# A change to a kernel

A Trainium2 kernel in Tile. Each change is traced through the code before it is run; then its result is given, and at the end why.

## The inputs

From the reference program:

~~~python
kernel_name = 'mk_gnn_ffn_d4_gnn_r16_f6a6ba'
~~~

The reference program's inputs, by name, type and shape:

~~~text
x: float32 [3125, 256]
src: int32 [50000]
dst: int32 [50000]
edge_weight: float32 [50000]
L0_ffn_Wg: float32 [256, 8]
L0_ffn_bg: float32 [8]
L0_ffn_bias: float32 [8]
L0_ffn_W1: float32 [8, 256, 512]
L0_ffn_b1: float32 [8, 512]
L0_ffn_W2: float32 [8, 512, 256]
L0_ffn_b2: float32 [8, 256]
L1_gnn_W1: float32 [256, 256]
L1_gnn_att_src1: float32 [1, 4, 64]
L1_gnn_att_dst1: float32 [1, 4, 64]
L1_gnn_b1: float32 [256]
L1_gnn_W2: float32 [256, 256]
L1_gnn_att_src2: float32 [1, 4, 64]
L1_gnn_att_dst2: float32 [1, 4, 64]
L1_gnn_b2: float32 [256]
L1_ffn_router_w: float32 [8, 256]
L1_ffn_w1: float32 [8, 256, 256]
L1_ffn_b1: float32 [8, 256]
L1_ffn_w2: float32 [8, 256, 256]
L1_ffn_b2: float32 [8, 256]
L2_gnn_W: float32 [256, 256]
L2_gnn_b: float32 [256]
L2_gnn_W1: float32 [256, 256]
L2_gnn_b1: float32 [256]
L2_gnn_W2: float32 [256, 256]
L2_gnn_b2: float32 [256]
L2_ffn_W_gat: float32 [256, 16]
L2_ffn_att_src: float32 [4, 4]
L2_ffn_att_dst: float32 [4, 4]
L2_ffn_b_gat: float32 [16]
L2_ffn_ln_gamma: float32 [16]
L2_ffn_ln_beta: float32 [16]
L2_ffn_W1: float32 [4, 256, 512]
L2_ffn_b1: float32 [4, 512]
L2_ffn_W2: float32 [4, 512, 256]
L2_ffn_b2: float32 [4, 256]
L2_ffn_edge_index: int32 [2, 65536]
L3_gnn_W1_l: float32 [256, 256]
L3_gnn_b1: float32 [256]
L3_gnn_W1_r: float32 [256, 256]
L3_gnn_W2_l: float32 [256, 256]
L3_gnn_b2: float32 [256]
L3_gnn_W2_r: float32 [256, 256]
L3_ffn_Wg: float32 [256, 8]
L3_ffn_bg: float32 [8]
L3_ffn_W1: float32 [8, 256, 1024]
L3_ffn_b1: float32 [8, 1024]
L3_ffn_W2: float32 [8, 1024, 256]
L3_ffn_b2: float32 [8, 256]
~~~

## The kernel

This version passes the check below. Parts that the changes do not touch are left out, as marked.

~~~python
from contextlib import ExitStack, nullcontext
import concourse.bass as bass
import concourse.tile as tile
from concourse import mybir
from concourse._compat import with_exitstack
from concourse.masks import make_identity, make_upper_triangular
F32 = mybir.dt.float32
BF16 = mybir.dt.bfloat16
I32 = mybir.dt.int32
AF = mybir.ActivationFunctionType
OP = mybir.AluOpType
AX = mybir.AxisListType
PSUM = bass.MemoryType.PSUM
DRAM = bass.MemoryType.DRAM
P = 128
N = 3125
T = 25
NP = T * P
D = 256
DC = D // P
EPS = 1e-5
BIG = 1e30
NOWHERE = float((1 << 23) + (1 << 22))
GR = 4
TG = 5
CH = 256
# ... lines 27 to 32 stand in the diff
    def __init__(self, ctx, tc, a):
        self.ctx, self.tc, self.nc, self.a = ctx, tc, tc.nc, a
        self.turn = 0
        self.const = ctx.enter_context(tc.tile_pool(name="const", bufs=1))
        self.dram = ctx.enter_context(tc.tile_pool(name="dram", bufs=1, space=DRAM))
        nc = self.nc
        self.ident = self.const.tile([P, P], F32, name="ident")
        make_identity(nc, self.ident)
        self.iota = self.const.tile([P, P], F32, name="iota")
        nc.gpsimd.iota(self.iota, pattern=[[1, P]], base=0, channel_multiplier=0,
                       allow_small_or_imprecise_dtypes=True)
        self.pcol = self.const.tile([P, 1], F32, name="pcol")
        nc.gpsimd.iota(self.pcol, pattern=[[1, 1]], base=0, channel_multiplier=1,
                       allow_small_or_imprecise_dtypes=True)
        self.ones = self.const.tile([P, P], F32, name="ones")
        nc.vector.memset(self.ones, 1.0)
        self.before = self.const.tile([P, P], F32, name="before")
        make_upper_triangular(nc, self.before, val=1.0, diag=False)
        self.zero = self.const.tile([P, D + GR], F32, name="zero")
        nc.vector.memset(self.zero, 0.0)
        self.X = self.const.tile([P, T, D], F32, name="X")
        self.real = self.const.tile([P, 1], F32, name="real")
        nc.vector.tensor_scalar(self.real, self.pcol, float(N - (T - 1) * P), None, op0=OP.is_lt)
        self.far = self.const.tile([P, 1], F32, name="far")
        nc.vector.tensor_scalar(self.far, self.real, -1e6, 1e6, op0=OP.mult, op1=OP.add)
        self.regions = self.dram.tile([8 * RC, D], F32, name="regions")
        v = self.regions.rearrange("(q p r) d -> q p r d", p=P, r=8)
        for q in range(v.shape[0]):
            nc.scalar.dma_start(v[q], self.zero[:, None, 0:D].to_broadcast([P, 8, D]))
    def copy(self, out, in_):
        self.turn += 1
        if self.turn % 2:
            self.nc.vector.tensor_copy(out, in_)
        else:
            self.nc.scalar.copy(out, in_)
    def row(self, pool, src, n, name):
        t = pool.tile([P, n], F32, name=name)
        self.nc.sync.dma_start(t, src.partition_broadcast(P))
        return t
# ... lines 72 to 90 left out
    def layernorm(self, out):
        with self.tc.tile_pool(name="ln", bufs=2) as pool:
            for g in range(0, T, TG):
                self.norm_group(pool, out[:, g:g + TG, :], g)
    def norm_group(self, pool, o, g):
        nc, G = self.nc, TG
        x = self.X[:, g:g + G, :]
        m = pool.tile([P, G], F32, name="ln_m")
        nc.vector.tensor_reduce(m, x, AX.X, OP.add)
        nc.vector.tensor_scalar_mul(m, m, 1.0 / D)
        nc.vector.tensor_tensor(o, x, m[:, :, None].to_broadcast([P, G, D]), OP.subtract)
        sq = pool.tile([P, G, D], F32, name="ln_sq")
        nc.scalar.activation(sq, o, AF.Square)
        v = pool.tile([P, G], F32, name="ln_v")
        nc.vector.tensor_reduce(v, sq, AX.X, OP.add)
        nc.vector.tensor_scalar(v, v, 1.0 / D, EPS, op0=OP.mult, op1=OP.add)
        r = pool.tile([P, G], F32, name="ln_r")
        self.rsqrt(pool, r, v)
        nc.vector.tensor_tensor(o, o, r[:, :, None].to_broadcast([P, G, D]), OP.mult)
    def transposed(self, out, src):
        nc = self.nc
        with self.tc.tile_pool(name="tr", bufs=2, space=PSUM) as pool:
# ... lines 113 to 117 left out
    def load_edges(self, pool, src, E, C, dtype, fill, name):
        nc = self.nc
        t = pool.tile([P, C], dtype, name=name)
        full = E // C
        if full < P:
            nc.vector.memset(t, fill)
        nc.sync.dma_start(t[:full, :], src[0:full * C].rearrange("(p c) -> p c", c=C))
        if E > full * C:
            nc.sync.dma_start(t[full:full + 1, 0:E - full * C],
                              src[full * C:E].rearrange("(o c) -> o c", o=1))
        return t
    def sort(self, keep, name, key, gidx, ew, E, K, clamp):
        nc, tc = self.nc, self.tc
        C = -(-E // P)
        s = Sorted()
        s.K = K
        s.rec = keep.tile([P, K, 4], F32, name=f"{name}_rec")
        s.gi = keep.tile([P, K], I32, name=f"{name}_gi")
        s.ki = keep.tile([P, K], I32, name=f"{name}_ki")
        s.first = keep.tile([P, K], F32, name=f"{name}_first")
        s.same = keep.tile([P, K], F32, name=f"{name}_same")
        s.last = keep.tile([P, T], I32, name=f"{name}_last")
        s.lastm = keep.tile([P, T], I32, name=f"{name}_lastm")
        table = self.dram.tile([P * K, 4], F32, name=f"{name}_table")
        with tc.tile_pool(name=f"{name}_out", bufs=1, side="right") as outp, \
                tc.tile_pool(name=f"{name}_tmp", bufs=1, side="right") as pool, \
                tc.tile_pool(name=f"{name}_ps", bufs=1, space=PSUM) as psp:
            ki = self.load_edges(pool, key, E, C, I32, 1 << 20, "so_ki")
            gi = self.load_edges(pool, gidx, E, C, I32, 0, "so_gi")
            pad = pool.tile([P, K, 4], F32, name="so_pad")
# ... lines 148 to 150 left out
            rec = outp.tile([P, C, 4], F32, name="so_rec")
# ... lines 152 to 155 left out
            tmp = pool.tile([P, C], I32, name="so_t")
# ... lines 157 to 168 left out
            with tc.tile_pool(name=f"{name}_big", bufs=1, side="right") as big:
# ... lines 170 to 175 left out
                cum = pool.tile([P, T + 1], F32, name="so_cum")
                nc.vector.memset(cum[:, 0:1], 0.0)
                nc.vector.tensor_copy(cum[:, 1:], S[:, :, C - 1])
                cnt = pool.tile([P, T], F32, name="so_cnt")
# ... lines 180 to 237 left out
    def gather(self, out, table, idx):
        return self.nc.gpsimd.indirect_dma_start(
            out=out, out_offset=None, in_=table[:, :],
            in_offset=bass.IndirectOffsetOnAxis(ap=idx, axis=0))
    def edge_sum(self, name, s, W, message, weighted, out):
        nc, tc = self.nc, self.tc
        K = s.K
        sums = self.dram.tile([K * P, W], F32, name=f"{name}_sums")
        with tc.tile_pool(name="es_o", bufs=4) as op, tc.tile_pool(name="es_r", bufs=3) as rp, \
                tc.tile_pool(name="es_ps", bufs=4, space=PSUM) as psp:
# ... lines 248 to 266 left out
    def table_sum(self, name, s, table, TW, W, weighted, out):
        with self.tc.tile_pool(name="ts_g", bufs=10) as gp:
            def message(k):
                t = gp.tile([P, TW], F32, name="ts_row")
                self.gather(t, table, s.gi[:, k:k + 1])
                return t[:, :W]
            self.edge_sum(name, s, W, message, weighted, out)
# ... lines 274 to 277 left out
    def attention(self, name, s, xT, W, att_src, att_dst, C, out):
        nc, tc = self.nc, self.tc
        H = 4
        K = s.K
        HW = H * (C + 1)
        TW = HW + H
        small = C < 64
        with ExitStack() as ctx:
# ... lines 286 to 293 left out
            with tc.tile_pool(name="at_w", bufs=1) as wp, tc.tile_pool(name="at_tmp", bufs=2) as tp, \
                    tc.tile_pool(name="at_ps", bufs=2, space=PSUM) as psp:
# ... lines 296 to 312 left out
            GW = TW if small else H
            eg = pool.tile([P, K, GW], F32, name="at_eg")
            es = eg[:, :, GW - H:GW]
            with tc.tile_pool(name="mx", bufs=1) as mp, tc.tile_pool(name="mx_v", bufs=3) as vp, \
                    tc.tile_pool(name="mx_ps", bufs=4, space=PSUM) as psp:
# ... lines 318 to 348 left out
            SEG = K // 4
            with tc.tile_pool(name="ew", bufs=2) as ep, tc.tile_pool(name="ew_g", bufs=8) as gp, \
                    tc.tile_pool(name="ew_m", bufs=4) as mp:
                seg = {}
                def weights(i):
                    k0 = i * SEG
# ... lines 355 to 377 left out
            own = pool.tile([P, T, H], F32, name="at_own")
# ... lines 379 to 382 left out
            av = acc.rearrange("p t (h c) -> p t h c", h=H)
# ... lines 384 to 386 left out
            den = own
# ... lines 388 to 396 left out
    def logits(self, out, xT, wg, E):
        nc = self.nc
        with self.tc.tile_pool(name="lg_ps", bufs=2, space=PSUM) as psp:
# ... lines 400 to 420 left out
        before = pool.tile([P, E, E], F32, name="t2_b")
# ... lines 422 to 441 left out
    def experts(self, xT, comb, W1, b1, W2, b2, act):
        nc, tc = self.nc, self.tc
        E, _, F = W1.shape
        FC = F // P
        G = 4
        with ExitStack() as ctx:
            cp = ctx.enter_context(tc.tile_pool(name="ex_c", bufs=1))
            wp = ctx.enter_context(tc.tile_pool(name="ex_w", bufs=2))
            hp = ctx.enter_context(tc.tile_pool(name="ex_h", bufs=2))
            p1 = ctx.enter_context(tc.tile_pool(name="ex_p1", bufs=3, space=PSUM))
            p2 = ctx.enter_context(tc.tile_pool(name="ex_p2", bufs=3, space=PSUM))
# ... lines 453 to 467 left out
            for e in range(E):
                w1 = wp.tile([P, DC, F], F32, name="ex_w1")
# ... lines 470 to 472 left out
                for t0 in range(0, T, G):
                    n = min(G, T - t0)
                    h = hp.tile([P, FC, G * P], F32, name="ex_h")
                    for f in range(FC):
                        ps = p1.tile([P, G * P], F32, name="ex_a")
                        for c in range(DC):
                            nc.tensor.matmul(ps[:, :n * P], w1[:, c, f * P:(f + 1) * P],
                                             xT[:, c, t0 * P:(t0 + n) * P],
                                             start=c == 0, stop=c == DC - 1)
                        nc.scalar.activation(h[:, f, :n * P], ps[:, :n * P], act, bias=bb[:, e, f:f + 1])
                    for i in range(n):
                        t = t0 + i
                        po = p2.tile([P, D], F32, name="ex_o")
                        for f in range(FC):
                            nc.tensor.matmul(po, h[:, f, i * P:(i + 1) * P], w2[:, f, :],
                                             start=f == 0, stop=f == FC - 1)
                        nc.vector.scalar_tensor_tensor(self.X[:, t, :], po, comb[:, t, e:e + 1],
                                                       self.X[:, t, :], op0=OP.mult, op1=OP.add)
    def load(self):
        nc, x = self.nc, self.a["x"]
        nc.vector.memset(self.X[:, T - 1, :], 0.0)
        full = (T - 1) * P
        v = x[0:full, :].rearrange("(t p) d -> p t d", p=P)
        for g in range(0, T - 1, 6):
            nc.sync.dma_start(self.X[:, g:g + 6, :], v[:, g:g + 6, :])
        nc.sync.dma_start(self.X[0:N - full, T - 1, :], x[full:N, :])
    def store(self, out):
        nc = self.nc
        full = (T - 1) * P
        v = out[0:full, :].rearrange("(t p) d -> p t d", p=P)
        for g in range(0, T - 1, 6):
            nc.sync.dma_start(v[:, g:g + 6, :], self.X[:, g:g + 6, :])
# ... lines 505 to 524 stand in the diff
            self.layernorm(xn[:, :, 0:D])
            table = self.dram.tile([NP, D + GR], F32, name="r0_table")
            self.store_rows(table, xn, D + GR)
            acc = pool.tile([P, T, D + 1], F32, name="r0_acc")
            self.table_sum("r0", self.by_src, table, D + GR, D + 1, True, acc)
            for t in range(T):
                nc.vector.tensor_add(self.X[:, t, :], self.X[:, t, :], acc[:, t, 0:D])
            nc.vector.tensor_copy(self.deg, acc[:, :, D])
    def moe_input(self, pool, add=False):
        xT = pool.tile([P, DC, NP], F32, name="xT")
        with self.tc.tile_pool(name="mi", bufs=1) as p:
            xn = p.tile([P, T, D], F32, name="xn")
            self.layernorm(xn)
            self.transposed(xT, xn)
            if add:
                for t in range(T):
                    self.nc.vector.tensor_add(self.X[:, t, :], self.X[:, t, :], xn[:, t, :])
        return xT
    def router(self, pool, wg, bias, E, transpose):
        nc, a = self.nc, self.a
        wgs = pool.tile([P, DC, E], F32, name="gd_wg")
        if transpose:
            with self.tc.tile_pool(name="gd_r", bufs=1) as rp, self.tc.tile_pool(name="gd_p", bufs=1, space=PSUM) as psp:
                r = rp.tile([E, D], F32, name="gd_rw")
                nc.sync.dma_start(r, a[wg])
                for c in range(DC):
                    ps = psp.tile([P, E], F32, name="gd_ps")
                    nc.tensor.transpose(ps, r[:, c * P:(c + 1) * P], self.ident[0:E, 0:E])
# ... lines 553 to 555 left out
        return wgs, [self.row(pool, a[b], E, f"gd_bias{i}") for i, b in enumerate(bias)]
    def first_max(self, pool, sel, m, v, down, E):
        nc, G = self.nc, TG
        nc.vector.tensor_reduce(m, v, AX.X, OP.max)
        eq = pool.tile([P, G, E], F32, name="fm_e")
        nc.vector.tensor_tensor(eq, v, m[:, :, None].to_broadcast([P, G, E]), OP.is_equal)
# ... lines 562 to 565 left out
    def gated(self, wg, bias, E, w1, b1, w2, b2, act, probs=False, transpose=False, add=False, between=None):
        nc, tc, a = self.nc, self.tc, self.a
        n = self.turns = getattr(self, "turns", 0) + 1
        F = a[w1].shape[2]
        FC = F // P
        K = (2 * N + E * (CH - 1)) // CH
        with ExitStack() as ctx:
# ... lines 573 to 580 left out
            base = pool.tile([P, T + 1, E], F32, name="gd_base")
            nc.gpsimd.iota(base[:, 0, :], pattern=[[RC, E]], base=0, channel_multiplier=0,
                           allow_small_or_imprecise_dtypes=True)
# ... lines 584 to 586 left out
            with tc.tile_pool(name="gh", bufs=2) as hp, tc.tile_pool(name="ln", bufs=2) as lp, \
                    tc.tile_pool(name="gh_x", bufs=3) as xp, \
                    tc.tile_pool(name="gh_tr", bufs=2, space=PSUM) as ptr, \
                    tc.tile_pool(name="gh_lg", bufs=2, space=PSUM) as plg, \
                    tc.tile_pool(name="gh_cn", bufs=2, space=PSUM) as pcn:
                for g in range(0, T, TG):
                    G = TG
                    gs = slice(g, g + G)
                    xn = xp.tile([P, G, D], F32, name="gh_xn")
# ... lines 596 to 599 left out
                    for t in range(G):
                        pt = ptr.tile([P, DC, P], F32, name="gh_pt")
                        for c in range(DC):
                            nc.tensor.transpose(pt[:, c, :], xn[:, t, c * P:(c + 1) * P], self.ident)
                        xt = hp.tile([P, DC, P], F32, name="gh_xt")
# ... lines 605 to 646 left out
                    pc = pcn.tile([P, 2, G, E], F32, name="gh_pc")
# ... lines 648 to 660 left out
                    for t in range(G):
                        for i in range(2):
                            ins = nc.gpsimd.indirect_dma_start(
# ... lines 664 to 667 left out
            cnt = pool.tile([P, E], F32, name="gd_cnt")
# ... lines 669 to 693 left out
            hot = pool.tile([E, K], F32, name="gd_hot")
# ... lines 695 to 708 left out
            with tc.tile_pool(name="gx_w", bufs=2) as wp, tc.tile_pool(name="gx_x", bufs=2) as xp, \
                    tc.tile_pool(name="gx_h", bufs=2) as hp, tc.tile_pool(name="gx_y", bufs=2) as yp, \
                    tc.tile_pool(name="gx_pt", bufs=2, space=PSUM) as pt_, \
                    tc.tile_pool(name="gx_pa", bufs=3, space=PSUM) as pa_, \
                    tc.tile_pool(name="gx_po", bufs=3, space=PSUM) as po_:
# ... lines 714 to 729 left out
                last = None
                for k in range(K):
                    with tc.issue_after(prev.ins) if k else nullcontext():
                        e = nc.sync.value_load(ci[0:1, 0, k:k + 1], min_val=0, max_val=E - 1)
                        r = nc.sync.value_load(ci[0:1, 1, k:k + 1], min_val=0, max_val=E * RC - CH)
                    xs = xp.tile([P, CJ, D], F32, name="gx_xs")
                    nc.sync.dma_start(xs, regions[bass.ds(r, CH), :].rearrange("(j p) d -> p j d", p=P))
                    w1s = wp.tile([P, DC, F], F32, name="gx_w1")
                    nc.sync.dma_start(w1s, a[w1][bass.ds(e, 1), :, :].rearrange("o (c p) f -> p (o c) f", p=P))
                    w2s = wp.tile([P, FC, D], F32, name="gx_w2")
                    nc.sync.dma_start(w2s, a[w2][bass.ds(e, 1), :, :].rearrange("o (c p) d -> p (o c) d", p=P))
                    b2s = wp.tile([P, D], F32, name="gx_b2")
                    prev = nc.sync.dma_start(b2s, a[b2][bass.ds(e, 1), :].rearrange("o d -> (o d)").partition_broadcast(P))
                    pt = pt_.tile([P, DC, CH], F32, name="gx_pt")
                    for j in range(CJ):
                        for c in range(DC):
                            nc.tensor.transpose(pt[:, c, j * P:(j + 1) * P], xs[:, j, c * P:(c + 1) * P], self.ident)
                    xt = xp.tile([P, DC, CH], F32, name="gx_xt")
                    nc.vector.tensor_copy(xt, pt)
                    h = hp.tile([P, FC, CH], F32, name="gx_h")
                    for f in range(FC):
                        ps = pa_.tile([P, CH], F32, name="gx_pa")
                        for c in range(DC):
                            nc.tensor.matmul(ps, w1s[:, c, f * P:(f + 1) * P], xt[:, c, :], start=c == 0, stop=c == DC - 1)
                        nc.scalar.activation(h[:, f, :], ps, act, bias=bias1[:, f, k:k + 1])
                    if last:
                        second(*last)
                    last = (k, h, w2s, b2s)
                second(*last)
            with tc.tile_pool(name="gb", bufs=6) as bp:
                for t in range(T):
                    for i in range(2):
                        y = bp.tile([P, D], F32, name="gb_y")
                        self.gather(y, results, at[i][:, t:t + 1])
                        nc.vector.scalar_tensor_tensor(self.X[:, t, :], y, w[i][:, t:t + 1], self.X[:, t, :],
# ... lines 765 to 771 stand in the diff
            xT = self.moe_input(pool)
            h1 = pool.tile([P, T, D], F32, name="r1_h")
            for i in (1, 2):
                self.attention(f"r1{i}", self.by_dst, xT, a[f"L1_gnn_W{i}"],
                               a[f"L1_gnn_att_src{i}"].rearrange("o h c -> (o h c)"),
                               a[f"L1_gnn_att_dst{i}"].rearrange("o h c -> (o h c)"), 64, h1)
                b = self.row(pool, a[f"L1_gnn_b{i}"], D, f"r1_b{i}")
                for t in range(T):
                    nc.vector.tensor_add(h1[:, t, :], h1[:, t, :], b)
                    if i == 1:
                        nc.vector.tensor_scalar_max(h1[:, t, :], h1[:, t, :], 0.0)
                    else:
                        nc.vector.tensor_add(self.X[:, t, :], self.X[:, t, :], h1[:, t, :])
                if i == 1:
                    self.transposed(xT, h1)
    def r1_ffn(self):
        self.gated("L1_ffn_router_w", (), 8, "L1_ffn_w1", "L1_ffn_b1", "L1_ffn_w2", "L1_ffn_b2",
                   AF.Gelu, probs=True, transpose=True, add=True)
    def r2_gnn(self):
        nc, tc, a = self.nc, self.tc, self.a
        with tc.tile_pool(name="r2", bufs=1) as pool:
# ... lines 793 to 795 left out
            nc.vector.tensor_scalar_add(dv, self.deg, 1.0)
            nc.vector.tensor_scalar(ok, dv, 0.0, None, op0=OP.is_gt)
            sd = pool.tile([P, T], F32, name="r2_sd")
            no = pool.tile([P, T], F32, name="r2_no")
            nc.vector.tensor_scalar(no, ok, -1.0, 1.0, op0=OP.mult, op1=OP.add)
            nc.vector.tensor_tensor(sd, dv, ok, OP.mult)
            nc.vector.tensor_add(sd, sd, no)
# ... lines 803 to 805 left out
            with tc.tile_pool(name="r2_w", bufs=1) as wp, tc.tile_pool(name="r2_ps", bufs=2, space=PSUM) as psp:
# ... lines 807 to 812 left out
            table = self.dram.tile([NP, D], F32, name="r2_table")
            self.store_rows(table, xw, D)
            acc = pool.tile([P, T, D], F32, name="r2_acc")
# ... lines 816 to 821 left out
            with tc.tile_pool(name="r2_m", bufs=1) as wp, tc.tile_pool(name="r2_h", bufs=2) as hp, \
                    tc.tile_pool(name="r2_p1", bufs=2, space=PSUM) as p1, \
                    tc.tile_pool(name="r2_p2", bufs=2, space=PSUM) as p2:
                w1 = self.weight(wp, a["L2_gnn_W1"], "r2_W1")
                w2 = self.weight(wp, a["L2_gnn_W2"], "r2_W2")
                b1 = self.column(wp, a["L2_gnn_b1"], "r2_b1")
                b2 = self.row(wp, a["L2_gnn_b2"], D, "r2_b2")
# ... lines 829 to 845 left out
    def r2_ffn(self):
        nc, tc, a = self.nc, self.tc, self.a
        E, Q = 4, 16
        with tc.tile_pool(name="q", bufs=1) as pool:
            xT = self.moe_input(pool)
            sc = pool.tile([P, T, E], F32, name="q_sc")
            with tc.tile_pool(name="q1", bufs=1) as qp:
# ... lines 853 to 856 left out
                bg = self.row(qp, a["L2_ffn_b_gat"], Q, "q_bg")
                ga = self.row(qp, a["L2_ffn_ln_gamma"], Q, "q_ga")
                be = self.row(qp, a["L2_ffn_ln_beta"], Q, "q_be")
                all_ = [P, T, Q]
                nc.vector.tensor_tensor(ag, ag, bg[:, None, :].to_broadcast(all_), OP.add)
                m = qp.tile([P, T], F32, name="q_m")
                nc.vector.tensor_reduce(m, ag, AX.X, OP.add)
                nc.vector.tensor_scalar_mul(m, m, 1.0 / Q)
                nc.vector.tensor_tensor(ag, ag, m[:, :, None].to_broadcast(all_), OP.subtract)
                sq = qp.tile(all_, F32, name="q_sq")
                nc.vector.tensor_mul(sq, ag, ag)
                nc.vector.tensor_reduce(m, sq, AX.X, OP.add)
                nc.vector.tensor_scalar(m, m, 1.0 / Q, EPS, op0=OP.mult, op1=OP.add)
                r = qp.tile([P, T], F32, name="q_r")
                self.rsqrt(qp, r, m)
                nc.vector.tensor_tensor(ag, ag, r[:, :, None].to_broadcast(all_), OP.mult)
                nc.vector.tensor_tensor(ag, ag, ga[:, None, :].to_broadcast(all_), OP.mult)
                nc.vector.tensor_tensor(ag, ag, be[:, None, :].to_broadcast(all_), OP.add)
                nc.vector.tensor_reduce(sc, ag.rearrange("p t (h e) -> p t e h", e=E), AX.X, OP.add)
                nc.vector.tensor_scalar_mul(sc, sc, 1.0 / E)
            comb = self.top2(pool, sc, E, False)
            self.experts(xT, comb, a["L2_ffn_W1"], a["L2_ffn_b1"], a["L2_ffn_W2"], a["L2_ffn_b2"], AF.Gelu)
    def r3_gnn(self):
        nc, tc, a = self.nc, self.tc, self.a
        TW = D + GR
        with tc.tile_pool(name="r3", bufs=1) as pool:
            xn = pool.tile([P, T, TW], F32, name="r3_xn")
            nc.vector.memset(xn[:, :, D:], 1.0)
            self.layernorm(xn[:, :, 0:D])
            inv = pool.tile([P, T], F32, name="r3_inv")
            acc = pool.tile([P, T, D + 1], F32, name="r3_acc")
# ... lines 888 to 894 stand in the diff
                with tc.tile_pool(name="r3_w", bufs=1) as wp, tc.tile_pool(name="r3_t", bufs=3) as tp, \
                        tc.tile_pool(name="r3_pt", bufs=2, space=PSUM) as pt, \
                        tc.tile_pool(name="r3_po", bufs=2, space=PSUM) as pp:
                    wl = self.weight(wp, a[f"L3_gnn_W{i}_l"], "r3_wl")
                    wr = self.weight(wp, a[f"L3_gnn_W{i}_r"], "r3_wr")
                    b = self.row(wp, a[f"L3_gnn_b{i}"], D, "r3_b")
                    for t in range(T):
                        nc.vector.tensor_scalar_mul(acc[:, t, 0:D], acc[:, t, 0:D], inv[:, t:t + 1])
                        ps = pt.tile([P, 2 * DC, P], F32, name="r3_ps")
                        for c in range(DC):
                            nc.tensor.transpose(ps[:, c, :], acc[:, t, c * P:(c + 1) * P], self.ident)
                            nc.tensor.transpose(ps[:, DC + c, :], xn[:, t, c * P:(c + 1) * P], self.ident)
                        tt = tp.tile([P, 2 * DC, P], F32, name="r3_tt")
                        nc.scalar.copy(tt, ps)
                        po = pp.tile([P, D], F32, name="r3_o")
                        for c in range(2 * DC):
                            nc.tensor.matmul(po, tt[:, c, :], (wl if c < DC else wr)[:, c % DC, :],
                                             start=c == 0, stop=c == 2 * DC - 1)
                        if i == 1:
                            nc.vector.tensor_add(xn[:, t, 0:D], po, b)
                            nc.vector.tensor_scalar_max(xn[:, t, 0:D], xn[:, t, 0:D], 0.0)
                        else:
                            nc.vector.tensor_add(self.X[:, t, :], self.X[:, t, :], b)
# ... lines 918 to 932 stand in the diff
    + ["L1_gnn_" + n for n in ("W1", "att_src1", "att_dst1", "b1", "W2", "att_src2", "att_dst2", "b2")]
    + ["L1_ffn_" + n for n in ("router_w", "w1", "b1", "w2", "b2")]
    + ["L2_gnn_" + n for n in ("W", "b", "W1", "b1", "W2", "b2")]
    + ["L2_ffn_" + n for n in ("W_gat", "att_src", "att_dst", "b_gat", "ln_gamma", "ln_beta",
                               "W1", "b1", "W2", "b2", "edge_index")]
    + ["L3_gnn_" + n for n in ("W1_l", "b1", "W1_r", "W2_l", "b2", "W2_r")]
    + ["L3_ffn_" + n for n in ("Wg", "bg", "W1", "b1", "W2", "b2")]
)
def kernel(**inputs):
    import numpy as np
    import concourse.bacc as bacc
    from concourse.bass_utils import run_bass_kernel_spmd
    nc = bacc.Bacc("TRN2", target_bir_lowering=False, num_devices=1)
    arrays, args = {}, {}
    for name in _INS:
        v = np.ascontiguousarray(inputs[name])
        arrays[f"in_{name}"] = v
        args[name] = nc.dram_tensor(f"in_{name}", v.shape, mybir.dt.from_np(v.dtype), kind="ExternalInput").ap()
    out = nc.dram_tensor("out_x", (N, D), F32, kind="ExternalOutput").ap()
    with tile.TileContext(nc) as tc:
        network(tc, args, out)
    r = run_bass_kernel_spmd(nc, [arrays], core_ids=[0])
    return r.results[0]["out_x"]
~~~

## The check

Each version is built for the chip and then run in the instruction-level simulator with its race detector on. The run must end, and the outputs must be finite and agree with the reference within bounds. A version can fail by a data race, a semaphore race, a deadlock, NaN or inf, wrong values, a read of memory that it has not written, or a refusal by the build. The simulator fills memory that was never written with NaN and refuses most reads of bytes that still belong to an earlier tile. Tile gives a tile its slot at its first write; tiles of one tag take their slots in the order in which the code first writes them, while other ready work may be reordered; a deadlock over slots is found when the kernel is built. The race detector takes semaphore waits and drains, with what follows from them, as order. Queue order serves between TensorE's matmuls and transposes, except in the row-tile case below; on another engine it does not order a compute instruction's write after an earlier compute instruction's read, whatever the distance. It also counts as data races, when nothing orders them, two engines on one PSUM bank and 32-partition quadrant, reads included; two matmuls from different row tiles of one tiling mode into one bank and quadrant; and two Pool instructions in which different Q7 cores both read or both write the same 16 partitions, the cores being counted from each operand's start partition. A wait on an engine's compute instruction covers its earlier compute instructions. Most reads of SBUF or PSUM bytes last written under another tensor's name are refused, padding included.

## Change 1, to the kernel above

~~~diff
--- before.py
+++ after.py
@@ -27,6 +27,12 @@
 CJ = CH // P
 RC = 3328
 LOW = -3e38
+NE = 50000
+KB = 17
+KL = 8
+RF = 6
+FAR = 1 << 20
+HX = D + 4
 class Sorted:
     pass
 class Net:
@@ -505,20 +511,20 @@
         nc.sync.dma_start(out[full:N, :], self.X[0:N - full, T - 1, :])
     def sort_src(self):
         a = self.a
-        *_, self.by_src = self.sort(self.const, "bs", a["src"], a["dst"], a["edge_weight"], 50000, 416, False)
+        *_, self.by_src = self.sort(self.edges, "bs", a["src"], a["dst"], a["edge_weight"], 50000, 416, False)
     def sort_dst(self):
         a = self.a
-        self.dst_steps = self.sort(self.const, "bd", a["dst"], a["src"], None, 50000, 416, False)
+        self.dst_steps = self.sort(self.edges, "bd", a["dst"], a["src"], None, 50000, 416, False)
         next(self.dst_steps)
     def sort_dst_end(self):
         *_, self.by_dst = self.dst_steps
     def sort_own(self):
         ei = self.a["L2_ffn_edge_index"]
-        keep = self.ctx.enter_context(self.tc.tile_pool(name="own", bufs=1))
+        keep = self.way.enter_context(self.tc.tile_pool(name="own", bufs=1))
         *_, self.by_own = self.sort(keep, "bo", ei[1], ei[0], None, 65536, 540, True)
     def r0_gnn(self):
         nc, tc = self.nc, self.tc
-        self.deg = self.const.tile([P, T], F32, name="deg")
+        self.deg = self.edges.tile([P, T], F32, name="deg")
         with tc.tile_pool(name="r0", bufs=1) as pool:
             xn = pool.tile([P, T, D + GR], F32, name="r0_xn")
             nc.vector.memset(xn[:, :, D:], 1.0)
@@ -765,7 +771,7 @@
                                                        op0=OP.mult, op1=OP.add)
     def r0_ffn(self):
         self.gated("L0_ffn_Wg", ("L0_ffn_bg", "L0_ffn_bias"), 8, "L0_ffn_W1", "L0_ffn_b1",
-                   "L0_ffn_W2", "L0_ffn_b2", AF.Relu, between=self.sort_dst_end)
+                   "L0_ffn_W2", "L0_ffn_b2", AF.Relu, between=None if self.fast else self.sort_dst_end)
     def r1_gnn(self):
         nc, tc, a = self.nc, self.tc, self.a
         with tc.tile_pool(name="r1", bufs=1) as pool:
@@ -888,7 +894,10 @@
             for i in (1, 2):
                 table = self.dram.tile([NP, TW], F32, name=f"r3_table{i}")
                 self.store_rows(table, xn, TW)
-                self.table_sum(f"r3{i}", self.by_dst, table, TW, D + 1, False, acc)
+                if self.fast:
+                    self.dst_sum(f"r3{i}", table, TW, D + 1, acc)
+                else:
+                    self.table_sum(f"r3{i}", self.by_dst, table, TW, D + 1, False, acc)
                 if i == 1:
                     nc.vector.tensor_scalar_max(inv, acc[:, :, D], 1.0)
                     nc.vector.reciprocal(inv, inv)
@@ -918,15 +927,317 @@
                             nc.vector.tensor_add(self.X[:, t, :], self.X[:, t, :], po)
     def r3_ffn(self):
         self.gated("L3_ffn_Wg", ("L3_ffn_bg",), 8, "L3_ffn_W1", "L3_ffn_b1", "L3_ffn_W2", "L3_ffn_b2", AF.Gelu)
+class ByDst:
+    pass
+class Fast(Net):
+    def look(self):
+        nc, tc, a = self.nc, self.tc, self.a
+        keep = self.const
+        E, C = NE, -(-NE // P)
+        s = self.d = ByDst()
+        s.kb = [KB] * (T - 1) + [KL]
+        s.k0 = [KB * b for b in range(T)]
+        s.K = sum(s.kb)
+        s.beg = keep.tile([P, T], I32, name="fa_beg")
+        self.flag = keep.tile([P, 1], I32, name="fa_flag")
+        s.table = self.dram.tile([E + P * KB + P, RF], F32, name="fa_table")
+        with tc.tile_pool(name="fl", bufs=1) as pool, tc.tile_pool(name="fl_ps", bufs=1, space=PSUM) as psp:
+            ki = self.load_edges(pool, a["dst"], E, C, I32, FAR, "fl_ki")
+            gi = self.load_edges(pool, a["src"], E, C, I32, 0, "fl_gi")
+            w = self.load_edges(pool, a["edge_weight"], E, C, F32, 0.0, "fl_ew")
+            kp = pool.tile([P, C], I32, name="fl_kp")
+            kn = pool.tile([P, C], I32, name="fl_kn")
+            left = E - C * (P - 1)
+            for t, value in ((kp, -1), (kn, FAR)):
+                nc.vector.memset(t, value)
+            nc.scalar.dma_start(kp[0:1, 1:C], a["dst"][0:C - 1].rearrange("(o c) -> o c", o=1))
+            nc.scalar.dma_start(kp[1:P - 1, :], a["dst"][C - 1:C * (P - 1) - 1].rearrange("(p c) -> p c", c=C))
+            nc.scalar.dma_start(kp[P - 1:P, 0:left], a["dst"][E - left - 1:E - 1].rearrange("(o c) -> o c", o=1))
+            nc.scalar.dma_start(kn[0:P - 1, :], a["dst"][1:C * (P - 1) + 1].rearrange("(p c) -> p c", c=C))
+            nc.scalar.dma_start(kn[P - 1:P, 0:left - 1], a["dst"][E - left + 1:E].rearrange("(o c) -> o c", o=1))
+            rec = pool.tile([P, C, RF], F32, name="fl_rec")
+            nc.vector.tensor_copy(rec[:, :, 0], gi)
+            nc.vector.tensor_copy(rec[:, :, 1], ki)
+            nc.vector.tensor_copy(rec[:, :, 2], w)
+            nc.vector.tensor_tensor(rec[:, :, 3], ki, kp, OP.not_equal)
+            nc.vector.tensor_tensor(rec[:, :, 4], ki, kn, OP.not_equal)
+            nc.sync.dma_start(s.table[0:P * C, :].rearrange("(p c) f -> p (c f)", p=P), rec.rearrange("p c f -> p (c f)"))
+            n = (E + P * KB + P - P * C) // P
+            pad = pool.tile([P, n, RF], F32, name="fl_pad")
+            nc.vector.memset(pad, 0.0)
+            nc.vector.memset(pad[:, :, 1:2], float(FAR))
+            nc.sync.dma_start(s.table[P * C:P * C + n * P, :].rearrange("(p c) f -> p (c f)", p=P),
+                              pad.rearrange("p c f -> p (c f)"))
+            lim = pool.tile([P, T + 1], F32, name="fl_lim")
+            nc.gpsimd.iota(lim, pattern=[[P, T + 1]], base=0, channel_multiplier=0, allow_small_or_imprecise_dtypes=True)
+            below = pool.tile([P, T + 1, C], BF16, name="fl_below")
+            key = rec[:, :, 1]
+            nc.vector.tensor_tensor(below, key[:, None, :].to_broadcast([P, T + 1, C]),
+                                    lim[:, :, None].to_broadcast([P, T + 1, C]), OP.is_lt)
+            cnt = pool.tile([P, T + 2], F32, name="fl_cnt")
+            nc.vector.tensor_reduce(cnt[:, 0:T + 1], below, AX.X, OP.add)
+            odd = pool.tile([P, C], F32, name="fl_odd")
+            nc.vector.tensor_tensor(odd, ki, kn, OP.is_gt)
+            nc.vector.tensor_reduce(cnt[:, T + 1:T + 2], odd, AX.X, OP.add)
+            ps = psp.tile([P, T + 2], F32, name="fl_ps")
+            nc.tensor.matmul(ps, self.ones, cnt, start=True, stop=True)
+            tot = pool.tile([P, T + 2], F32, name="fl_tot")
+            nc.vector.tensor_copy(tot, ps)
+            nc.vector.tensor_copy(s.beg, tot[:, 0:T])
+            over = pool.tile([P, T + 1], F32, name="fl_over")
+            nc.vector.tensor_sub(over[:, 0:T], tot[:, 1:T + 1], tot[:, 0:T])
+            nc.vector.tensor_scalar_add(over[:, 0:T - 1], over[:, 0:T - 1], float(-P * KB))
+            nc.vector.tensor_scalar_add(over[:, T - 1:T], over[:, T - 1:T], float(-P * KL))
+            nc.vector.tensor_copy(over[:, T:T + 1], tot[:, T + 1:T + 2])
+            f = pool.tile([P, 1], F32, name="fl_f")
+            nc.vector.tensor_reduce(f, over, AX.X, OP.max)
+            nc.vector.tensor_scalar(self.flag, f, 0.0, None, op0=OP.is_le)
+    def take_edges(self):
+        nc, tc = self.nc, self.tc
+        s, K = self.d, self.d.K
+        keep = self.edges
+        s.rel = keep.tile([P, K], F32, name="fa_rel")
+        s.gi = keep.tile([P, K], I32, name="fa_gi")
+        s.last = keep.tile([P, K], F32, name="fa_last")
+        s.neg = keep.tile([P, K], F32, name="fa_neg")
+        s.drop = keep.tile([P, K], F32, name="fa_drop")
+        s.cum = keep.tile([P, K], F32, name="fa_cum")
+        s.dropT = keep.tile([4, T, P], BF16, name="fa_dropT")
+        s.relT = self.dram.tile([K, P], BF16, name="fa_relT")
+        with tc.tile_pool(name="te", bufs=1) as pool, tc.tile_pool(name="te2", bufs=2) as p2, \
+                tc.tile_pool(name="te_ps", bufs=2, space=PSUM) as psp:
+            rec = pool.tile([P, K, RF], F32, name="te_rec")
+            prev = None
+            for b in range(T):
+                with tc.issue_after(prev.ins) if prev else nullcontext():
+                    r = nc.sync.value_load(s.beg[0:1, b:b + 1], min_val=0, max_val=NE)
+                k0, kb = s.k0[b], s.kb[b]
+                prev = nc.sync.dma_start(rec[:, k0:k0 + kb, :].rearrange("p k f -> p (k f)"),
+                                         s.table[bass.ds(r, P * kb), :].rearrange("(p k) f -> p (k f)", p=P))
+            base = pool.tile([P, K], F32, name="te_base")
+            nc.gpsimd.iota(base[:, 0:KB * (T - 1)], pattern=[[P, T - 1], [0, KB]], base=0, channel_multiplier=0,
+                           allow_small_or_imprecise_dtypes=True)
+            nc.vector.memset(base[:, KB * (T - 1):], float(P * (T - 1)))
+            nc.vector.tensor_sub(s.rel, rec[:, :, 1], base)
+            nc.vector.tensor_scalar_min(s.rel, s.rel, 255.0)
+            nc.vector.tensor_scalar(s.neg, s.rel, float(P), -BIG, op0=OP.is_ge, op1=OP.mult)
+            nc.vector.tensor_copy(s.gi, rec[:, :, 0])
+            nc.vector.tensor_copy(s.last, rec[:, :, 4])
+            go = pool.tile([P, K], F32, name="te_go")
+            nc.vector.memset(go, 1.0)
+            for k in s.k0:
+                nc.vector.memset(go[:, k:k + 1], 0.0)
+            st = pool.tile([P, K], F32, name="te_st")
+            nc.vector.tensor_tensor_scan(st, go, rec[:, :, 3], 0.0, OP.mult, OP.max)
+            nc.vector.tensor_scalar_mul(s.cum, st, -BIG)
+            nc.vector.tensor_scalar(go, go, -1.0, 1.0, op0=OP.mult, op1=OP.add)
+            nc.vector.tensor_max(go, go, rec[:, :, 3])
+            nc.vector.tensor_scalar_mul(s.drop, go, -BIG)
+            for b in range(T):
+                e = p2.tile([P, 4], F32, name="te_e")
+                k = s.k0[b] + s.kb[b] - 1
+                nc.vector.tensor_copy(e, s.cum[:, k:k + 1].to_broadcast([P, 4]))
+                ps = psp.tile([4, P], F32, name="te_p4")
+                nc.tensor.transpose(ps, e, self.ident)
+                nc.vector.tensor_copy(s.dropT[:, b, :], ps)
+            W = 104
+            for k in range(0, K, W):
+                ps = psp.tile([W, P], F32, name="te_pr")
+                nc.tensor.transpose(ps, s.rel[:, k:k + W], self.ident)
+                r = p2.tile([W, P], BF16, name="te_r")
+                nc.vector.tensor_copy(r, ps)
+                nc.sync.dma_start(s.relT[k:k + W, :], r)
+    def hot(self, pool, b):
+        s = self.d
+        k0, kb = s.k0[b], s.kb[b]
+        hd = pool.tile([P, KB, P], F32, name="hot")
+        self.nc.vector.tensor_tensor(hd[:, :kb, :], self.iota[:, None, :].to_broadcast([P, kb, P]),
+                                     s.rel[:, k0:k0 + kb, None].to_broadcast([P, kb, P]), OP.is_equal)
+        return hd
+    def head_weights(self, pool, W, att_src, att_dst):
+        nc = self.nc
+        we = pool.tile([P, DC, HX + 4], F32, name="hw_w")
+        nc.sync.dma_start(we[:, :, 0:D], W.rearrange("(c p) n -> p c n", p=P))
+        for i, v in enumerate((att_src, att_dst)):
+            av = self.row(pool, v, D, f"hw_a{i}")
+            tmp = pool.tile([P, DC, D], F32, name="hw_t")
+            nc.vector.tensor_tensor(tmp, we[:, :, 0:D], av[:, None, :].to_broadcast([P, DC, D]), OP.mult)
+            nc.vector.tensor_reduce(we[:, :, D + 4 * i:D + 4 * i + 4], tmp.rearrange("p c (h d) -> p c h d", h=4), AX.X, OP.add)
+        return we
+    def heads(self, psp, pool, we, src, rows, ad, sf, t):
+        nc = self.nc
+        pt = psp.tile([P, DC, P], F32, name="hd_pt")
+        for c in range(DC):
+            nc.tensor.transpose(pt[:, c, :], src[:, c * P:(c + 1) * P], self.ident)
+        xt = pool.tile([P, DC, P], F32, name="hd_xt")
+        nc.scalar.copy(xt, pt)
+        ps = psp.tile([P, HX + 4], F32, name="hd_ps")
+        for c in range(DC):
+            nc.tensor.matmul(ps, xt[:, c, :], we[:, c, :], start=c == 0, stop=c == DC - 1)
+        hx = pool.tile([P, HX], F32, name="hd_hx")
+        nc.scalar.copy(hx, ps[:, 0:HX])
+        nc.sync.dma_start(rows[t * P:(t + 1) * P, :], hx)
+        nc.vector.tensor_copy(ad[:, t, :], ps[:, HX:HX + 4])
+        z = pool.tile([P, 4], F32, name="hd_z")
+        nc.vector.tensor_add(z, hx[:, D:HX], ad[:, t, :])
+        nc.vector.scalar_tensor_tensor(sf[:, t, :], z, 0.2, z, op0=OP.mult, op1=OP.max)
+    def attend(self, rows, ad, sf, finish):
+        nc, tc, s = self.nc, self.tc, self.d
+        with ExitStack() as ctx:
+            rp = ctx.enter_context(tc.tile_pool(name="ad_r", bufs=2))
+            hp = ctx.enter_context(tc.tile_pool(name="ad_h", bufs=2))
+            tp = ctx.enter_context(tc.tile_pool(name="ad_t", bufs=2))
+            mp = ctx.enter_context(tc.tile_pool(name="ad_m", bufs=1))
+            sp = ctx.enter_context(tc.tile_pool(name="ad_s", bufs=2))
+            psc = ctx.enter_context(tc.tile_pool(name="ad_pc", bufs=1, space=PSUM))
+            psx = ctx.enter_context(tc.tile_pool(name="ad_px", bufs=1, space=PSUM))
+            psa = ctx.enter_context(tc.tile_pool(name="ad_pa", bufs=2, space=PSUM))
+            for b in range(T):
+                k0, kb = s.k0[b], s.kb[b]
+                ks = slice(k0, k0 + kb)
+                rt = rp.tile([P, KB, HX], F32, name="ad_rows")
+                for k in range(kb):
+                    self.gather(rt[:, k, :], rows, s.gi[:, k0 + k:k0 + k + 1])
+                es = rt[:, :kb, D:HX]
+                hx = sp.tile([P, HX], F32, name="ad_hx")
+                nc.sync.dma_start(hx, rows[b * P:(b + 1) * P, :])
+                hd = self.hot(hp, b)
+                v = sp.tile([P, 4, KB], F32, name="ad_v")
+                nc.vector.tensor_copy(v[:, :, :kb], es.rearrange("p k h -> p h k"))
+                F = sp.tile([P, 4, KB], F32, name="ad_F")
+                for h in range(4):
+                    nc.vector.tensor_tensor_scan(F[:, h, :kb], s.drop[:, ks], v[:, h, :kb], -BIG, OP.add, OP.max)
+                e = sp.tile([P, 4], F32, name="ad_e")
+                nc.vector.tensor_copy(e, F[:, :, kb - 1])
+                pc = psc.tile([4, P], F32, name="ad_pt")
+                nc.tensor.transpose(pc, e, self.ident)
+                cT = sp.tile([4, P + 1], F32, name="ad_cT")
+                nc.vector.memset(cT[:, 0:1], -BIG)
+                nc.vector.tensor_tensor_scan(cT[:, 1:P + 1], s.dropT[:, b, :], pc, -BIG, OP.add, OP.max)
+                pb = psc.tile([P, 4], F32, name="ad_pb")
+                nc.tensor.transpose(pb, cT[:, 0:P], self.ident[0:4, 0:4])
+                q = sp.tile([P, 4, KB], F32, name="ad_q")
+                nc.vector.tensor_tensor(q[:, :, :kb], pb[:, :, None].to_broadcast([P, 4, kb]),
+                                        s.cum[:, None, ks].to_broadcast([P, 4, kb]), OP.add)
+                nc.vector.tensor_max(F[:, :, :kb], F[:, :, :kb], q[:, :, :kb])
+                R = sp.tile([P, KB, 5], F32, name="ad_R")
+                nc.vector.tensor_tensor(R[:, :kb, 0:4], F[:, :, :kb].rearrange("p h k -> p k h"),
+                                        s.last[:, ks, None].to_broadcast([P, kb, 4]), OP.mult)
+                nc.vector.tensor_copy(R[:, :kb, 4], s.last[:, ks])
+                pm = psc.tile([P, 5], F32, name="ad_pm")
+                for k in range(kb):
+                    nc.tensor.matmul(pm, hd[:, k, :], R[:, k, :], start=k == 0, stop=k == kb - 1)
+                no = sp.tile([P, 1], F32, name="ad_no")
+                nc.vector.tensor_scalar(no, pm[:, 4:5], -1.0, BIG, op0=OP.add, op1=OP.mult)
+                nd = sp.tile([P, 8], F32, name="ad_nd")
+                nc.vector.tensor_copy(nd[:, 0:4], ad[:, b, :])
+                top = sp.tile([P, 4], F32, name="ad_top")
+                nc.vector.scalar_tensor_tensor(top, pm[:, 0:4], no, hx[:, D:HX], op0=OP.add, op1=OP.max)
+                nc.vector.tensor_add(top, top, ad[:, b, :])
+                nc.vector.scalar_tensor_tensor(nd[:, 4:8], top, 0.2, top, op0=OP.mult, op1=OP.max)
+                nb = sp.tile([P, 3, 8], BF16, name="ad_nb")
+                nc.vector.tensor_copy(nb[:, 0, :], nd)
+                r1 = sp.tile([P, 8], F32, name="ad_r1")
+                nc.vector.tensor_sub(r1, nd, nb[:, 0, :])
+                nc.vector.tensor_copy(nb[:, 1, :], r1)
+                nc.vector.tensor_sub(nb[:, 2, :], r1, nb[:, 1, :])
+                rb = tp.tile([P, KB * P], BF16, name="ad_rb")
+                nc.sync.dma_start(rb[:, :kb * P], s.relT[ks, :].rearrange("k p -> (k p)").partition_broadcast(P))
+                hT = tp.tile([P, KB * P], BF16, name="ad_hT")
+                nc.vector.tensor_scalar(hT[:, :kb * P], rb[:, :kb * P], self.pcol, None, op0=OP.is_equal)
+                px = psx.tile([P, KB, 24], F32, name="ad_px")
+                for k in range(kb):
+                    nc.tensor.matmul(px[:, k, :], hT[:, k * P:(k + 1) * P], nb.rearrange("p j f -> p (j f)"),
+                                     start=True, stop=True)
+                ex = sp.tile([P, KB, 8], F32, name="ad_ex")
+                nc.vector.tensor_reduce(ex[:, :kb, :], px[:, :kb, :].rearrange("p k (j f) -> p k f j", j=3), AX.X, OP.add)
+                z = sp.tile([P, KB, 4], F32, name="ad_z")
+                zz = z[:, :kb, :]
+                nc.vector.tensor_tensor(zz, es, ex[:, :kb, 0:4], OP.add)
+                nc.vector.scalar_tensor_tensor(zz, zz, 0.2, zz, op0=OP.mult, op1=OP.max)
+                nc.vector.tensor_tensor(zz, zz, ex[:, :kb, 4:8], OP.subtract)
+                nc.vector.tensor_tensor(zz, zz, s.neg[:, ks, None].to_broadcast([P, kb, 4]), OP.add)
+                m = mp.tile([P, KB, 4, 65], F32, name="ad_msg")
+                nc.scalar.activation(zz, zz, AF.Exp)
+                nc.scalar.copy(m[:, :kb, :, 64], zz)
+                nc.vector.tensor_tensor(m[:, :kb, :, 0:64], rt[:, :kb, 0:D].rearrange("p k (h c) -> p k h c", h=4),
+                                        zz[:, :, :, None].to_broadcast([P, kb, 4, 64]), OP.mult)
+                acc = psa.tile([P, 4, 65], F32, name="ad_acc")
+                for k in range(kb):
+                    nc.tensor.matmul(acc.rearrange("p h c -> p (h c)"), hd[:, k, :], m[:, k].rearrange("p h c -> p (h c)"),
+                                     start=k == 0, stop=k == kb - 1)
+                o4 = sp.tile([P, 4], F32, name="ad_o4")
+                nc.vector.tensor_sub(o4, sf[:, b, :], nd[:, 4:8])
+                nc.scalar.activation(o4, o4, AF.Exp)
+                den = sp.tile([P, 4], F32, name="ad_den")
+                nc.vector.tensor_add(den, acc[:, :, 64], o4)
+                nc.vector.tensor_scalar_max(den, den, 1e-16)
+                nc.vector.reciprocal(den, den)
+                o = sp.tile([P, D], F32, name="ad_out")
+                ov = o.rearrange("p (h c) -> p h c", h=4)
+                nc.vector.tensor_tensor(ov, hx[:, 0:D].rearrange("p (h c) -> p h c", h=4),
+                                        o4[:, :, None].to_broadcast([P, 4, 64]), OP.mult)
+                nc.vector.tensor_tensor(ov, ov, acc[:, :, 0:64], OP.add)
+                nc.vector.tensor_tensor(ov, ov, den[:, :, None].to_broadcast([P, 4, 64]), OP.mult)
+                finish(b, o)
+    def r1_gnn(self):
+        nc, tc, a = self.nc, self.tc, self.a
+        def att(i, which):
+            return a[f"L1_gnn_att_{which}{i}"].rearrange("o h c -> (o h c)")
+        with tc.tile_pool(name="r1", bufs=1) as pool, tc.tile_pool(name="r1_t", bufs=2) as tp, \
+                tc.tile_pool(name="r1_ps", bufs=1, space=PSUM) as psp:
+            rows = [self.dram.tile([NP, HX], F32, name=f"r1_rows{i}") for i in range(2)]
+            ad = [pool.tile([P, T, 4], F32, name=f"r1_ad{i}") for i in range(2)]
+            sf = [pool.tile([P, T, 4], F32, name=f"r1_sf{i}") for i in range(2)]
+            we = self.head_weights(pool, a["L1_gnn_W1"], att(1, "src"), att(1, "dst"))
+            with tc.tile_pool(name="ln", bufs=2) as lp, tc.tile_pool(name="r1_xn", bufs=2) as xp:
+                for g in range(0, T, TG):
+                    xn = xp.tile([P, TG, D], F32, name="r1_xn")
+                    self.norm_group(lp, xn, g)
+                    for t in range(TG):
+                        self.heads(psp, tp, we, xn[:, t, :], rows[0], ad[0], sf[0], g + t)
+            b1 = self.row(pool, a["L1_gnn_b1"], D, "r1_b1")
+            b2 = self.row(pool, a["L1_gnn_b2"], D, "r1_b2")
+            we2 = self.head_weights(pool, a["L1_gnn_W2"], att(2, "src"), att(2, "dst"))
+            def to_second(b, o):
+                nc.vector.tensor_add(o, o, b1)
+                nc.vector.tensor_scalar_max(o, o, 0.0)
+                self.heads(psp, tp, we2, o, rows[1], ad[1], sf[1], b)
+            def to_rows(b, o):
+                nc.vector.tensor_add(o, o, b2)
+                nc.vector.tensor_add(self.X[:, b, :], self.X[:, b, :], o)
+            self.attend(rows[0], ad[0], sf[0], to_second)
+            self.attend(rows[1], ad[1], sf[1], to_rows)
+    def dst_sum(self, name, table, TW, W, out):
+        nc, tc, s = self.nc, self.tc, self.d
+        with tc.tile_pool(name="ds_r", bufs=2) as rp, tc.tile_pool(name="ds_h", bufs=2) as hp, \
+                tc.tile_pool(name="ds_ps", bufs=2, space=PSUM) as psp:
+            for b in range(T):
+                k0, kb = s.k0[b], s.kb[b]
+                rt = rp.tile([P, KB, TW], F32, name="ds_rows")
+                for k in range(kb):
+                    self.gather(rt[:, k, :], table, s.gi[:, k0 + k:k0 + k + 1])
+                hd = self.hot(hp, b)
+                ps = psp.tile([P, W], F32, name="ds_sum")
+                for k in range(kb):
+                    nc.tensor.matmul(ps, hd[:, k, :], rt[:, k, 0:W], start=k == 0, stop=k == kb - 1)
+                self.copy(out[:, b, :], ps)
+FAST_STEPS = ("sort_src", "r0_gnn", "take_edges", "r0_ffn", "r1_gnn", "r1_ffn", "sort_own", "r2_gnn", "r2_ffn", "r3_gnn", "r3_ffn")
 STEPS = ("sort_src", "sort_dst", "r0_gnn", "r0_ffn", "r1_gnn", "r1_ffn", "sort_own", "r2_gnn", "r2_ffn",
          "r3_gnn", "r3_ffn")
 @with_exitstack
-def network(ctx: ExitStack, tc: tile.TileContext, a, out, steps=STEPS):
-    net = Net(ctx, tc, a)
+def network(ctx: ExitStack, tc: tile.TileContext, a, out):
+    net = Fast(ctx, tc, a)
     net.load()
-    for step in steps:
-        getattr(net, step)()
-    net.store(out)
+    net.look()
+    fits = tc.nc.values_load(net.flag[0:1, 0:1], min_val=0, max_val=1)
+    for fast in (True, False):
+        with cmp.Else() if not fast else tc.If(fits > 0) as cmp, ExitStack() as net.way:
+            net.fast = fast
+            net.edges = net.way.enter_context(tc.tile_pool(name="edges", bufs=1))
+            for step in FAST_STEPS if fast else STEPS:
+                getattr(Fast if fast else Net, step)(net)
+            net.store(out)
 _INS = (
     ["x", "src", "dst", "edge_weight"]
     + ["L0_ffn_" + n for n in ("Wg", "bg", "bias", "W1", "b1", "W2", "b2")]
~~~

### Trace

1. The hunks in order.
- Constants NE, KB=17, KL=8, RF=6, FAR, HX=260.
- `sort_src`, `sort_dst`, `deg` move to pool `edges`; `own` hangs on `self.way`.
- `r0_ffn`: `between` is None on the fast side.
- `r3_gnn`: `dst_sum` on the fast side.
- Class `Fast`: `look` (DRAM `fa_table`, SBUF `fl_*`, PSUM `fl_ps`), `take_edges` (`fa_*`, `te_*`, DRAM `fa_relT`), `heads`, `attend`, `r1_gnn`, `dst_sum`.
- `network`: both step lists are traced under `tc.If`/`Else`, selected by `flag`.

2. Shapes in `look`. C = 391, 128·391 = 50048, full = 50000//391 = 127, left = 50000 − 49657 = 343. `kp[1:127]` reads dst[390:49656], 126·391 elements. `kp[127,0:343]` reads dst[49656:49999]. `kn[0:127]` reads dst[1:49658], and `kn[127,0:342]` reads dst[49658:50000]. All are in bounds, over memsets that cover both tiles.

3. Table size. Rows: 50000 + 2176 + 128 = 52304. n = (52304 − 50048)//128 = 2256//128 = 17, so the pad covers rows 50048..52223. The deepest read in `take_edges` is r ≤ 50000 plus 2176 rows = 52176, inside the written rows. The unwritten 80 rows are never addressed.

4. Who writes `fl_rec`? The tile is `pool.tile([P, C, RF])` with RF = 6. The writers are `rec[:, :, 0]`, `1`, `2` (copies) and `3`, `4` (`not_equal`). No line writes `rec[:, :, 5]`, and no memset covers the tile, whereas `pad` gets `memset(pad, 0.0)`. The next instruction is `nc.sync.dma_start(s.table[0:P * C, :]..., rec.rearrange("p c f -> p (c f)"))`, which reads all 391·6 words per partition. Words 5, 11, ..., 2345 of each partition were never written under the name `fl_rec`.

5. Whose bytes are they? `look` runs right after `__init__` and `load`. The printed lines of those open only `const` and `dram`, which stay open. All tags in `fl` are distinct with bufs=1, so `fl_rec` takes SBUF no earlier printed tile has held. Whether `make_identity` or `make_upper_triangular` use scratch tiles is left out. On fresh memory, field 5 is NaN fill. The check names "a read of memory that it has not written" as a failure, so this DMA is such a read on every schedule, before the branch is reached.

6. Does the NaN reach a value? Field 5 goes to `fa_table`, then to `te_rec` by DMA. `take_edges` reads fields 1, 0, 4, 3 only. `look` reads field 1 as `key`. No engine computes on field 5, so outputs stay clean. The fault is the read itself, plus NaN lying in a DRAM tile.

7. Flag. `below` counts keys under 128·j, and the ones-matmul sums across partitions into 27 columns of one bank. `odd` counts ki > kn, which is nonzero when dst is unsorted. Padding has FAR against FAR and gives 0. For sorted dst, a full block averages 16·128 = 2048 edges against a limit of 2176, and the last averages 53·16 = 848 against 1024. How dst is drawn is left out, so the taken branch is unknown; both are built.

8. K = 17·24 + 8 = 416 = 4·104, so the `W = 104` loop runs k = 0, 104, 208, 312 and fills `relT` whole. `rel` is clamped to 255, which is exact in bf16. `dropT[:, b, :]` is written for all 25 b. `iota` plus memset cover `base` at 0..407 and 408..415.

9. PSUM banks in `Fast.r1_gnn`. `r1_ps`: `hd_pt` 1024 B and `hd_ps` 264·4 = 1056 B, 2 banks. `ad_pc`: three tags, 3 banks. `ad_px`: 17·24·4 = 1632 B, 1 bank. `ad_pa`: 1040 B × 2, 2 banks. The total is 8, exactly full. In `take_edges`, two tags × 2 give 4.

10. Two engines on `hd_ps`. `nc.scalar.copy(hx, ps[:, 0:HX])` and `nc.vector.tensor_copy(ad[:, t, :], ps[:, HX:HX + 4])` read one bank. The Trainium skill, PSUM — Partial Sum Buffer, counts read against read as a collision. Both access one tile, and Tile serializes same-bank pairs of two engines within a tensor. Closed.

11. PSUM operands. `pc`, `pb`, `pm`, `acc` each appear as the single PSUM tensor input of their vector instruction, and `no` is an SBUF pointer scalar. Each `px[:, k, :]` matmul has `start=True, stop=True`; it clears bits, not data, and nothing accumulates later. `pm`, `acc` and `ds_sum` start at k = 0. Widths 24, 260 and 257 are under 512. `hT` and `nb` are both bf16.

12. Slots. Tag `hw_w` has bufs=1 and two tiles: `we` and `we2`. All readers of `we` are the `heads` calls in the first loop, which need nothing from `we2`, so the slot frees before the second write. `hw_t` is used four times in sequence. `ad_msg` with bufs=1 is read by the `acc` matmuls of the same b. No cycle forms.

13. SBUF in `attend`, per partition: `ad_rows` 35360, `hot` 17408, `ad_rb` and `ad_hT` 17408, `ad_msg` 17680, X 25600, `dropT` 6400, and the two sorted sets and `fa_*` about 25 KiB. That is far under 208 KiB. In `look`, `below` is 26·391·2 = 20332 B, also small. The largest sums in `sort` are left out.

14. Partial tiles at b = 24, kb = 8. Every read uses `:kb`, or k < kb, of `rt`, `hd`, `v`, `F`, `R`, `px`, `m`. `cT` column 0 is memset and 1..128 scanned before `cT[:, 0:P]` is read. `rows` is written for t = 0..24 before the gathers, through the DRAM tile. In `dst_sum` the table rows are TW wide from `store_rows`, with `xn[:, :, D:]` memset.

15. Arithmetic extremes. `drop + state` reaches about −2e30, finite in fp32, and bf16 holds −1e30. Foreign edges in a block have rel ≥ 128, so `neg` sends Exp to 0. Maxima include the self term, so exponents are ≤ 0. No inf arises.

16. Low precision. `is_lt` into bf16 is elementwise, and its add-reduce writes F32 `cnt`. `tensor_sub(nb[:, 2, :], ...)` accumulates nothing. Whether the builder accepts memsets and scans in these forms, or `value_load` inside the `If`, the Trainium skill does not say.

17. Weighing. The unwritten field 5 of `fl_rec` is read on every schedule, in `look`, ahead of both branches, so it ranks first. A build refusal over the doubled program or the full 8 banks is possible, but no printed line shows one. The counter-case is that a DMA merely carries the NaN fill, which step 6 shows no arithmetic touches; the version would then run clean. The forecast is a failure at the `fa_table` DMA as a read of memory never written.

Verdict before the run: it reads memory that it has not written, or goes out of bounds (chance of passing: 36 in 100).

### Result

The version read memory that it had not written, or went out of bounds.

~~~text
RuntimeError: Attempt to read data for sbuf tensor fl_rec_146 (id: 22) accessed memory that's partially uninitialized
~~~

## Trying a fix

Step 4 of the trace found it: the partially uninitialized tensor `fl_rec_146` (id 22) is the tile `fl_rec`, whose field 5 no line writes. A repair must write that field before `rec` goes to `s.table`; a memset there keeps `RF = 6` and the table layout.

~~~diff
--- before.py
+++ after.py
@@ -957,4 +957,5 @@
             nc.scalar.dma_start(kn[P - 1:P, 0:left - 1], a["dst"][E - left + 1:E].rearrange("(o c) -> o c", o=1))
             rec = pool.tile([P, C, RF], F32, name="fl_rec")
+            nc.vector.memset(rec[:, :, 5:6], 0.0)
             nc.vector.tensor_copy(rec[:, :, 0], gi)
             nc.vector.tensor_copy(rec[:, :, 1], ki)
~~~

Fields 0 to 4 already have writers, so the memset of field 5 completes every word that the DMA reads, and Tile orders the DMA after it. No tile is added and the space is unchanged. The pad rows are fully set. The remaining risk is a fault hidden behind the early stop: the `If`/`Else` with values loaded inside it, the DRAM tags used in both branches, or the eight full PSUM banks of `r1_gnn`. Chance of passing: 74 in 100.

The patched version passed the check.

The run confirms that completing field 5 of `fl_rec` clears the refusal; the patched version was not run on a chip. The memset quiets the check: no compute engine reads that field, so the outputs come from the same fields as before. It gives up no part of the change. The cause says "A repair must write that field", which is false: dropping the unused field from the record would serve too. No other printed tile needs mending.

## Why change 1 failed

The rule that decides comes from the check: most reads of SBUF memory never written are refused, that of a DMA that only copies the bytes included. Before the change nothing could break it here, since neither `look` nor this record tile existed. By the code only the checker objects: compute engines read fields 0, 1, 3 and 4 of the record, so stale bytes reach no output (not run on a chip).

The trace in hindsight. Step 4 decided it, by the right cause, and step 6 holds.

Step 13 is false in "the two sorted sets and `fa_*` about 25 KiB": in the fast `attend` only `by_src` exists, since `sort_own` comes later. The printed tiles come to 13512 + 9984 + 104 (`fa_beg` and `fa_flag`) = 23600 bytes, with `fa_dropT` counted apart.

Step 12 is false in "All readers of `we` are the `heads` calls in the first loop": `head_weights` itself reads `we[:, :, 0:D]` in its two `tensor_tensor` multiplies. Those come before the loop, so the slot still frees.

The first result settles step 17's counter-case: carrying unwritten bytes is refused. The patched version keeps the 8 banks, both branches and the forms doubted in step 16, so the build accepts them. Which branch ran (step 7) stays unshown.

Step 5's "fresh memory" rested on unprinted helpers, and step 13 skipped the left-out `sort` sums.

To carry over. When a change adds a record tile filled field by field and then read whole, as by a DMA, count the written fields against the width constant; a spare field with no write or memset is an unwritten read even if nothing computes on it.
